# A change to a kernel

A Trainium2 kernel in raw Bass. Each change is traced through the code before it is run; then its result is given, and at the end why.

## The inputs

From the reference program:

~~~python
kernel_name = 'mk_flamingo_gated_d2_seqx_r8_46d15c'
~~~

The reference program's inputs, by name, type and shape:

~~~text
x: float32 [2, 256, 128]
ctx_1024: float32 [2, 512, 128]
mask_1x1xSxS2_bk0: bool [1, 1, 256, 512]
mask_BxSxS2_bk1: bool [2, 256, 512]
g_xattn: float32 [2]
g_ffn: float32 [2]
L0_xattn_Wq: float32 [128, 128]
L0_xattn_bq: float32 [128]
L0_xattn_Wk: float32 [128, 128]
L0_xattn_bk: float32 [128]
L0_xattn_Wv: float32 [128, 128]
L0_xattn_bv: float32 [128]
L0_xattn_Wo: float32 [128, 128]
L0_xattn_bo: float32 [128]
L0_ffn_weight: float32 [128, 128]
L1_xattn_W_Q: float32 [1024, 128]
L1_xattn_b_Q: float32 [1024]
L1_xattn_W_K: float32 [1024, 128]
L1_xattn_b_K: float32 [1024]
L1_xattn_W_V: float32 [1024, 128]
L1_xattn_b_V: float32 [1024]
L1_xattn_W_out: float32 [128, 1024]
L1_xattn_b_out: float32 [128]
L1_ffn_Wg: float32 [128, 32]
L1_ffn_W1: float32 [32, 128, 64]
L1_ffn_W2: float32 [32, 64, 128]
L1_ffn_W3: float32 [32, 128, 64]
L1_ffn_Ws1: float32 [128, 128]
L1_ffn_Ws2: float32 [128, 128]
L1_ffn_Ws3: float32 [128, 128]
~~~

## The kernel

This version passes the check below. Parts that the changes do not touch are left out, as marked.

~~~python
import concourse.bass as bass
from concourse import mybir
from contextlib import ExitStack
F32 = mybir.dt.float32
F32R = mybir.dt.float32r
BF16 = mybir.dt.bfloat16
U8 = mybir.dt.uint8
ALU = mybir.AluOpType
ACT = mybir.ActivationFunctionType
X = mybir.AxisListType.X
P = 128
B, SQ, SK = 2, 256, 512
TOK = B * SQ
NT = TOK // P
NC = B * SK // P
NQ = SQ // P
NK = SK // P
LN_EPS = 1e-5
COL, NCOLS = {}, 0
# ... lines 20 to 23 left out
EXPERTS, HID, TOP = 32, 64, 4
CAP = 4 * TOK * TOP // EXPERTS
PAIRS = EXPERTS // 2
HALVES = PAIRS + 1
# ... lines 28 to 31 left out
NKQ = 3
class Block:
    def __init__(self, m, layer, b, g, first):
        self.m, self.layer, self.b, self.g, self.first = m, layer, b, g, first
        self.heads, self.width, self.depth = ((4, 32, 8), (2, 64, 64))[layer]
        self.groups = (4, 8)[layer]
# ... lines 38 to 41 left out
        self.copy_at = self.mix_at + (2 if layer == 1 and not last else 1)
        self.out_at = self.copy_at + 1
def make_blocks():
    blocks, first = [], 0
    for layer in range(2):
        for b in range(B):
            for g in range((4, 8)[layer]):
                blocks.append(Block(len(blocks), layer, b, g, first))
                first = blocks[-1].end
# ... lines 51 to 59 stand in the diff
    for k in BLOCKS[8:]:
        plan.setdefault(k.first - 13, []).append(("k", k.m))
        plan.setdefault(k.first - 11, []).append(("q", k.m))
    for n, name in enumerate(("kn", "qn", "v0")):
        plan.setdefault(LN01_AT + 7 + n, []).append((name, 1))
    for two in range(8):
        for half in range(2):
            plan.setdefault(BLOCKS[8 + 2 * two].first - 4 + 4 * half, []).append(("v1", two, half))
    plan.setdefault(18, []).append(("turn_fw",))
    plan.setdefault(LN01_AT + 5, []).append(("ln", 0, 1))
    for b in range(B):
        for o, job in ((3, ("ln", 1, b)), (5, ("rotate", b)), (9, ("turn_xq", b)), (11, ("ffn", b)),
                       (15, ("ln", 2, b))):
            plan.setdefault(Y_DONE[0, b] + o, []).append(job)
    after = {}
# ... lines 75 to 81 stand in the diff
    place, count = {}, [0, 0]
    for j in order:
        i = 1 if j in last else number[j] % 2
        place[j] = (i, count[i])
        count[i] += 1
    highs, count = {}, 0
    for j in order:
        if j[0] in ("k", "q", "kn", "qn"):
            count += 1
            highs[j] = count
    return before, plan, after, number, place, highs
BEFORE, PLAN, AFTER, NUMBER, PLACE, HIGHS = make_plan()
# ... lines 94 to 99 stand in the diff
                    [("ctx", 0), ("ctx", 1)] + [("w1", g) for g in range(8)] + [("ctx", 2), ("ctx", 3)]))
EXPERT_PIECES = (slice(0, 6), slice(6, 12), slice(12, HALVES))
PIECES_FROM = 14
VALUES_AT = {4: (0, (0, 1, 2, 3)), 20: (1, (0,)), 22: (1, (1,)), 29: (1, (2,)), 37: (1, (3,))}
def mixes(k):
    return k.b + 1 if k.layer == 0 else k.m - 5
# ... lines 106 to 112 left out
def build(nc, a, out):
    ctx = ExitStack()
    with ctx:
        def sb(name, shape, dt=F32):
            return ctx.enter_context(nc.sbuf_tensor(name, shape, dt))
        def sem(name):
            return ctx.enter_context(nc.semaphore(name))
        bank = [ctx.enter_context(nc.psum_tensor(f"bank{i}", [P, 512], F32)) for i in range(8)]
        score_bank = bank[0:2]
# ... lines 122 to 128 stand in the diff
        lo_k, lo_q = cols[:, COL["lo_k"]], cols[:, COL["lo_q"]]
        lo_gate, gates = cols[:, COL["lo_gate"]], cols[:, COL["gates"]]
        bq00, bk00 = cols[:, COL["bq00"]], cols[:, COL["bk00"]]
        bq0, bk0, bv0, bq1, bk1, bv1 = (cols[:, COL[n]] for n in ("bq0", "bk0", "bv0", "bq1", "bk1", "bv1"))
        neg_half = cols[:, COL["neg_half"]]
        tanh_g = sb("tanh_g", [P, 4])
        warm = sb("warm", [P, 1])
        x_sb = sb("x_sb", [P, NT, P])
        xn = sb("xn", [P, NT, P])
        xnT = sb("xnT", [P, 2, TOK])
        x1_high = sb("x1_high", [P, TOK], F32R)
        x1_low = sb("x1_low", [P, TOK], F32R)
# ... lines 141 to 144 left out
        tmp = sb("tmp", [P, NQ, P])
# ... lines 146 to 160 left out
        we3 = shared[:, 0:HALVES * P].rearrange("p (e c) -> p e c", e=HALVES)
        parts = sb("parts", [P, 6144], F32R)
# ... lines 163 to 165 left out
        gateT = parts[:, 4096:4608]
        minus_bq0 = sb("minus_bq0", [P, 1])
        minus_bk0 = sb("minus_bk0", [P, 1])
        bo0 = sb("bo0", [P, P])
        w1_flat = sb("w1_flat", [P, 8 * 3 * P])
        w1_full = w1_flat[:, :].rearrange("p (g i c) -> p g i c", g=8, i=3)
        we1 = w1_flat[:, 0:HALVES * P].rearrange("p (e c) -> p e c", e=HALVES)
        w1_early = sb("w1_early", [P, 4, 2, 3, P], F32R)
# ... lines 174 to 176 left out
        bo1 = sb("bo1", [P, P])
        mask1 = sb("mask1", [P, B, NQ, SK], BF16)
        k1_high = sb("k1_high", [P, NKQ, SK], F32R)
        k1_low = sb("k1_low", [P, 2, SK], F32R)
        q1_split = sb("q1_split", [P, 2, 2, SQ], F32R)
        k1_both = sb("k1_both", [P, NKQ, 2, SK], F32R)
        high_k, high_q = k1_high[:, 2, :], x1_high[:, 0:SQ]
        q1 = sb("q1", [P, NKQ, 2, 2, SQ], F32R)
        q1_high, q1_both = q1[:, :, :, 0, :], q1[:, :, :, 1, :]
        small = sb("small", [P, 5 * P])
        fw, fq, fwT = (small[:, P * i:P * i + P] for i in range(3))
# ... lines 188 to 193 left out
        wg = sb("wg", [P, EXPERTS])
        we2 = sb("we2", [P, HALVES, P])
# ... lines 196 to 201 left out
        room = sb("room", [P, NQ])
        sel_b = sb("sel_b", [P, NT, EXPERTS], BF16)
        ex, sc, above, equal, run, sel, kept = (small[:, 64 * i:64 * i + 64].rearrange("p (t e) -> p t e", t=NQ) for i in range(7))
        wgt = small[:, 4 * P - 64:5 * P - 64].rearrange("p (t i e) -> p t i e", t=NQ, i=2)
# ... lines 206 to 212 stand in the diff
            return (w1_early if g < 4 else w1_late)[:, g % 4, n, :, :]
# ... lines 214 to 222 stand in the diff
        tanh_ready = sem("tanh_ready")
        fw_ready = sem("fw_ready")
        dve_step = sem("dve_step")
        var_ready = sem("var_ready")
# ... lines 227 to 229 left out
        scored = sem("scored")
        maxed = sem("maxed")
# ... lines 232 to 235 left out
        copied = [sem("copied0"), sem("copied1")]
        mixed = sem("mixed")
        mix_copied = sem("mix_copied")
        projected_out = sem("projected_out")
        job_done = sem("job_done")
        job_free = [sem("job_free0"), sem("job_free1")]
        half_done = sem("half_done")
# ... lines 243 to 250 left out
        x1_high_ready = sem("x1_high_ready")
# ... lines 252 to 254 left out
        y_used = sem("y_used")
# ... lines 256 to 258 left out
        spread_ready = sem("spread_ready")
        wgt_ready = sem("wgt_ready")
        gate_copied = sem("gate_copied")
        gateT_ready = sem("gateT_ready")
        u_ready = sem("u_ready")
        v_ready = sem("v_ready")
        g_ready = sem("g_ready")
# ... lines 266 to 271 stand in the diff
        def ln_tiles(n, b):
# ... lines 273 to 278 stand in the diff
        staged_q = nc.dram_tensor("staged_q", (B, P, 4, SQ), F32R, kind="Internal").ap()
        block = ctx.enter_context(nc.Block())
        @block.sync
        def _(sp):
            sp.dma_start(x_sb[:, 0:NQ, :], a["x"][:, 0:NQ, :]).then_inc(ld["x0"], 16)
            sp.dma_start(ctxT[:, 0:SK], a["ctxT"][:, 0:SK]).then_inc(ld["ctx0"], 16)
            sp.dma_start(m0_u8[:, :, :], a["mask0"]).then_inc(ld["m0"], 16)
            sp.dma_start(w0T[:, :, :], a["w0T"]).then_inc(ld["w0"], 16)
            sp.dma_start(x_sb[:, NQ:NT, :], a["x"][:, NQ:NT, :]).then_inc(ld["x1"], 16)
            sp.dma_start(ctxT[:, SK:2 * SK], a["ctxT"][:, SK:2 * SK]).then_inc(ld["ctx1"], 16)
            sp.dma_start(bo0[:, :], a["L0_xattn_bo"].partition_broadcast(P)).then_inc(ld["bo0"], 16)
            sp.dma_start(fw[:, :], a["L0_ffn_weight"]).then_inc(ld["fw"], 16)
            sp.dma_start(had[:, :], a["hadamard"]).then_inc(ld["had"], 16)
            def stage_k0(b):
                sp.wait_ge(*freed(("kn", b)))
# ... lines 294 to 335 left out
            def stack_k(k):
                i, s = k.m % 2, k.m % NKQ
                sp.wait_ge(*freed(("k", k.m)))
                sp.wait_ge(scored, BLOCKS[k.m - NKQ].end)
                for h in range(2):
                    sp.dma_start(k1_both[own[h], s, h, :].bitcast(F32), k1_low[own[h], i, :].bitcast(F32)).then_inc(k_stacked[s], 16)
                    sp.dma_start(k1_both[own[1 - h], s, h, :].bitcast(F32), k1_high[own[h], s, :].bitcast(F32)).then_inc(k_stacked[s], 16)
            def stack_q(k):
                i, s = k.m % 2, k.m % NKQ
                sp.wait_ge(*freed(("q", k.m)))
                sp.wait_ge(scored, BLOCKS[k.m - NKQ].end)
                for h in range(2):
                    sp.dma_start(q1[own[h], s, h, :, :].bitcast(F32),
                                 q1_split[own[h], i, 0, :].bitcast(F32).unsqueeze(1).to_broadcast([64, 2, SQ])).then_inc(q_stacked[s], 16)
                    sp.dma_start(q1_both[own[1 - h], s, h, :].bitcast(F32),
                                 q1_split[own[h], i, 1, :].bitcast(F32)).then_inc(q_stacked[s], 16)
            for t in sorted(PLAN):
                for j in PLAN[t]:
                    if j[0] in ("k", "q") and BLOCKS[j[1]].layer == 1:
# ... lines 355 to 366 stand in the diff
                             x_sb[:, NQ * b:NQ * b + NQ, :]).then_inc(stored, 16)
            sp.wait_ge(stored, 16 * B)
        @block.gpsimd
        def _(pool):
            late = [0]
            def publish_late(ins):
                late[0] += 1
                ins.then_inc(late_ready, 1)
                pool.wait_ge(late_ready, late[0])
            def rstd_of(n, b):
                pool.wait_ge(var_ready, LN[n, b] + 1)
                ts = ln_tiles(n, b)
                cols = slice(ts[0], ts[-1] + 1)
                pool.tensor_tensor(rstd[:, cols], veps[:, cols], neg_half[:, cols], ALU.pow).then_inc(rstd_ready, 1)
            def norm(u):
                pool.wait_ge(recipped, u + 1)
                p = probs[:, u % NP, :]
                pool.tensor_scalar(p, p, rsum[:, u % NCOL:u % NCOL + 1], 1.0, ALU.mult, ALU.mult).then_inc(normed, 1)
            splits = [0]
            def split(high, low, full, ready):
                splits[0] += 1
                pool.tensor_scalar(high, full, 1.0, 1.0, ALU.mult, ALU.mult).then_inc(split_step, 1)
                pool.wait_ge(split_step, splits[0])
                pool.tensor_tensor(low, full, high.bitcast(F32), ALU.subtract).then_inc(ready, 1)
            def split_part(what, n):
                if what == "ctx":
                    if n % 2 == 0:
                        pool.wait_ge(ld[f"ctx{n // 2}"], 16)
                    c = slice(n * SQ, (n + 1) * SQ)
                    split(ctx_high[:, c], ctx_low[:, c], ctxT[:, c], ctx_split)
                else:
                    pool.wait_ge(ld["w1"], 16)
# ... lines 399 to 404 stand in the diff
            rstd_of(0, 0)
            pool.wait_ge(ld["m0"], 16)
            pool.tensor_scalar(mask0[:, :, :], m0_u8[:, :, :], FAR, -FAR, ALU.mult, ALU.add).then_inc(mask_ready[0], 1)
            publish_late(pool.memset(q0[:, 1:4, :, :].bitcast(F32), 0.0))
# ... lines 409 to 411 left out
            def values(b, g):
                if b:
                    pool.wait_ge(mixed, g + 1)
                pool.wait_ge(*freed(("v0", b)))
                cols_of = [x[:, :, :].rearrange("p k (h j c) -> p k h j c", h=4, j=4)[:, :, :, g, :] for x in (val[:, g, :, :], v_flat)]
                pool.tensor_scalar(cols_of[0], cols_of[1], 1.0, 1.0, ALU.mult, ALU.mult).then_inc(val_ready, 1)
            for t in range(-LEAD, TOTAL):
                if 0 <= t + LEAD - 3 < TOTAL:
                    norm(t + LEAD - 3)
                if t in VALUES_AT:
                    b, groups = VALUES_AT[t]
                    for g in groups:
# ... lines 424 to 429 stand in the diff
                    if t == Y_DONE[0, b] + 1:
                        rstd_of(1, b)
                    if t == Y_DONE[0, b] + 13:
                        rstd_of(2, b)
                if t == Y_DONE[1, 0] + 2:
                    rstd_of(3, 0)
                if t >= 12 and t % 2 == 0 and t < 12 + 2 * B * NQ:
                    pool.wait_ge(ld["m1"], 16)
                    b, i = divmod((t - 12) // 2, NQ)
                    pool.tensor_scalar(mask1[:, b, i, :], m1_u8[:, b, i, :], -FAR, 0.0, ALU.mult,
                                       ALU.add).then_inc(mask_ready[1], 1)
                if t == TOTAL // 2 + 8:
                    pool.wait_ge(normed, t + LEAD - 2)
                    publish_late(pool.memset(ones32[:, :], 1.0))
                    publish_late(pool.memset(ones_b[:, :], 1.0))
                    publish_late(pool.affine_select(out=before_b[:, :], in_=ones_b[:, :], compare_op=ALU.is_gt,
# ... lines 446 to 452 stand in the diff
            act.dma_start(cols[:, :], a["cols"]).then_inc(ld["cols"], 16)
            act.dma_start(ident[:, :], a["ident"]).then_inc(ld["ident"], 16)
            def exp(u):
                act.wait_ge(maxed, u + 1)
# ... lines 457 to 463 left out
            def copy_turned(u):
                k, h, qt = unit(u)
                act.wait_ge(turned, u + 1)
                if k.m >= 2:
                    act.wait_ge(mixed, k.m - 1)
                act.activation(probsT[:, k.m % 2, h, :, qt * P:qt * P + P],
                               turn_bank[u % 2][:, :].rearrange("p (k q) -> p k q", q=P),
                               ACT.Copy).then_inc(copied[u % 2], 1)
# ... lines 472 to 478 left out
            def job(j):
# ... lines 480 to 484 left out
                if name in ("k", "q"):
                    k = BLOCKS[j[1]]
                    cols = SK if name == "k" else SQ
                    i, row = k.m % 2, slice(k.g, k.g + 1)
                    if k.layer == 0:
                        high, sign, bias = ((high_q, lo_q, minus_bq0), (high_k, lo_k, minus_bk0))[name == "k"]
                        act.wait_ge(minus_ready, 2)
                        act.activation(high, job_bank[:, 0:cols], ACT.Identity, bias=bias[:, 0:1],
                                       scale=sign[:, 0:1]).then_inc(high_ready, 1)
                        return
                    bias = (bq1, bk1)[name == "k"]
                    if name == "k":
                        act.wait_ge(scored, BLOCKS[k.m - NKQ].end)
                        high = k1_high[:, k.m % NKQ, :]
                    else:
# ... lines 500 to 503 left out
                        high = q1_split[:, i, 0, :]
                    act.activation(high, job_bank[:, 0:cols], ACT.Identity, bias=bias[:, row]).then_inc(high_ready, 1)
                elif name == "kn":
                    act.activation(k1_high[:, j[1], :], job_bank[:, :], ACT.Identity, bias=bk0[:, 0:1]).then_inc(high_ready, 1)
                elif name == "qn":
                    act.activation(q1_split[:, j[1], 0, :], job_bank[:, 0:SQ], ACT.Identity, bias=bq0[:, 0:1]).then_inc(high_ready, 1)
                elif name == "ln":
                    ts = ln_tiles(*j[1:])
# ... lines 512 to 517 stand in the diff
                    act.activation(xh[:, :, :].rearrange("p t c -> p (t c)"), job_bank[:, 0:SQ], ACT.Copy).then_inc(free, 1)
                elif name == "turn_fw":
                    act.activation(fwT[:, :], job_bank[:, 0:P], ACT.Copy).then_inc(free, 1)
                elif name == "turn_xq":
                    act.activation(xqT[:, :], job_bank[:, 0:SQ], ACT.Copy).then_inc(free, 1)
                elif name == "logits":
                    act.wait_ge(lmax_ready, j[1] + 1)
                    for t in range(NQ):
                        ins = act.activation(ex[:, t, :], job_bank[:, t * EXPERTS:(t + 1) * EXPERTS], ACT.Exp,
                                             bias=lg[:, t:t + 1], accum_out=ls[:, t:t + 1])
                        ins.then_inc(*((free, 1) if t == NQ - 1 else (half_done, 1)))
                elif name == "turn_gate":
                    act.activation(gate_full[:, :], job_bank[0:2 * EXPERTS, 0:SQ], ACT.Copy).then_inc(gate_copied, 1)
                    act.activation(gate_hi[:, :], job_bank[0:2 * EXPERTS, 0:SQ], ACT.Copy).then_inc(free, 1)
            act.wait_ge(warm_ready, 1)
            act.activation(warm[:, :], warm[:, :], ACT.Exp)
            act.wait_ge(ld["cols"], 16)
            for j in BEFORE:
                job(j)
            act.activation(tanh_g[:, :], gates[:, :], ACT.Tanh).then_inc(tanh_ready, 1)
            def attend(t):
                for k in BLOCKS:
                    if t == k.copy_at and (k.layer or k.g == 3):
                        mix_copy(k)
                for j in PLAN.get(t - 1, ()):
                    job(j)
                if 0 <= t + LEAD - 2 < TOTAL:
                    exp(t + LEAD - 2)
                if 0 <= t - 1 < TOTAL and on_act(t - 1):
# ... lines 547 to 572 stand in the diff
            def step(ins):
                steps[0] += 1
                ins.then_inc(dve_step, 1)
                dve.wait_ge(dve_step, steps[0])
            def steps_of(instructions):
                for ins in instructions:
                    steps[0] += 1
                    ins.then_inc(dve_step, 1)
                dve.wait_ge(dve_step, steps[0])
            def ln_stats(n, b):
# ... lines 583 to 585 left out
                cols = slice(ts[0], ts[-1] + 1)
                dve.tensor_scalar(veps[:, cols], mv[:, cols, 1], LN_EPS, None, ALU.add).then_inc(var_ready, 1)
            def ln_norm(n, b):
                dve.wait_ge(rstd_ready, LN[n, b] + 1)
                for t in ln_tiles(n, b):
                    dve.tensor_scalar(xn[:, t, :], x_sb[:, t, :], mv[:, t, 0:1], rstd[:, t:t + 1],
# ... lines 592 to 598 stand in the diff
                dve.scalar_tensor_tensor(out=x, in0=y, scalar=tanh_g[:, gate:gate + 1], in1=x,
                                         op0=ALU.mult, op1=ALU.add).then_inc(y_used, 1)
                dve.wait_ge(y_used, 2 * layer + b + 1)
            def mask_max(u):
                k, h, qt = unit(u)
                dve.wait_ge(scored, u + 1)
# ... lines 605 to 608 left out
                dve.tensor_tensor_reduce(out=masked[:, u % NS, :], in0=score_bank[u % 2][:, :], in1=mask,
                                         scale=-float(k.depth) ** -0.5, scalar=3.0e38, op0=ALU.add, op1=ALU.min,
                                         accum_out=neg_max[:, c:c + 1]).then_inc(maxed, 1)
# ... lines 612 to 617 left out
            def copy_turned(u):
                k, h, qt = unit(u)
                dve.wait_ge(turned, u + 1)
                if k.m >= 2:
                    dve.wait_ge(mixed, k.m - 1)
                dve.tensor_copy(probsT[:, k.m % 2, h, :, qt * P:qt * P + P],
                                turn_bank[u % 2][:, :].rearrange("p (k q) -> p k q", q=P)).then_inc(copied[u % 2], 1)
            def job(j):
                name, n = j[0], NUMBER[j]
                job_bank, free = job_banks[PLACE[j][0]], job_free[PLACE[j][0]]
                if name == "v0":
                    dve.wait_ge(job_done, n + 1)
# ... lines 630 to 632 left out
                elif name in ("kn", "qn"):
                    dve.wait_ge(high_ready, HIGHS[j])
                    if name == "kn":
                        low, bank_in, bias, high = k1_low[:, j[1], :], job_bank[:, :], bk0, k1_high[:, j[1], :]
                    else:
                        low, bank_in, bias, high = q1_split[:, j[1], 1, :], job_bank[:, 0:SQ], bq0, q1_split[:, j[1], 0, :]
                    dve.scalar_tensor_tensor(out=low, in0=bank_in, scalar=bias[:, 0:1], in1=high.bitcast(F32),
                                             op0=ALU.add, op1=ALU.subtract).then_inc(free, 1)
                elif name == "v1":
                    two, half = j[1:]
                    dve.wait_ge(job_done, n + 1)
                    if two >= 1:
# ... lines 645 to 652 stand in the diff
                    k = BLOCKS[j[1]]
                    i, row = k.m % 2, slice(k.g, k.g + 1)
                    if k.layer == 0:
                        dve.wait_ge(high_ready, HIGHS[j])
                        if name == "k":
                            dve.scalar_tensor_tensor(out=k0[:, 0, :], in0=job_bank[:, :], scalar=bk00[:, 0:1], in1=high_k.bitcast(F32),
                                                     op0=ALU.add, op1=ALU.add).then_inc(free, 1)
                            return
                        for h in range(4):
                            r = slice(32 * h, 32 * h + 32)
                            ins = dve.scalar_tensor_tensor(out=q0[r, 0, h, :], in0=job_bank[r, 0:SQ], scalar=bq00[r, 0:1],
                                                           in1=high_q[r, :].bitcast(F32), op0=ALU.add, op1=ALU.add)
                            ins.then_inc(q0_ready if h < 3 else free, 1)
                        return
                    dve.wait_ge(high_ready, HIGHS[j])
                    if name == "k":
# ... lines 669 to 672 left out
                        low, bank_in, bias, high = k1_low[:, i, :], job_bank[:, :], bk1, k1_high[:, k.m % NKQ, :]
                    else:
# ... lines 675 to 678 left out
                        low, bank_in, bias, high = q1_split[:, i, 1, :], job_bank[:, 0:SQ], bq1, q1_split[:, i, 0, :]
# ... lines 680 to 795 left out
            for t in range(-LEAD, EXPERTS_AT):
# ... lines 797 to 804 left out
                if 0 <= t - 1 < TOTAL and not on_act(t - 1):
                    copy_turned(t - 1)
                if t in (11, 12, 13):
                    ternary(t - 11)
                if t == LN01_AT:
                    dve.wait_ge(ld["x1"], 16)
                    ln_stats(0, 1)
                if t == LN01_AT + 2:
                    ln_norm(0, 1)
# ... lines 814 to 838 stand in the diff
                for t, src in enumerate(tiles):
                    ins = pe.transpose(dst[0:rows, t * P:t * P + P], src, ident[:, :])
                return ins
            def three(dst, high, low, moving_high, moving_low):
                pe.matmul(dst, high, moving_high, start=True, stop=False)
                pe.matmul(dst, high, moving_low, start=False, stop=False)
                return pe.matmul(dst, low, moving_high, start=False, stop=True)
            def job(j):
# ... lines 847 to 850 left out
                if name in ("k", "q"):
                    k = BLOCKS[j[1]]
                    if k.layer == 1:
                        pe.wait_ge(w1_split, k.g + 1)
                        high, low = (w1_part(n, k.g)[:, 0 if name == "q" else 1, :] for n in range(2))
                        if name == "q":
                            pe.wait_ge(*freed(("ln", 2, k.b)))
                            c = slice(k.b * SQ, k.b * SQ + SQ)
                            ins = three(job_bank[:, 0:SQ], high, low, x1_high[:, c], x1_low[:, c])
                        else:
                            pe.wait_ge(ctx_split, 2 * k.b + 2)
                            c = slice(k.b * SK, k.b * SK + SK)
                            ins = three(job_bank[:, :], high, low, ctx_high[:, c], ctx_low[:, c])
# ... lines 864 to 866 left out
                    if name == "q":
                        pe.wait_ge(*freed(("ln", 0, 0)))
                        ins = pe.matmul(job_bank[:, 0:SQ], w00T[:, 0, :], xnT[:, 0, 0:SQ], start=True, stop=True)
# ... lines 870 to 961 left out
            def mix(k):
# ... lines 963 to 977 left out
                for i in range(NK):
                    for h in range(k.heads):
                        ins = pe.matmul(mix_bank[w * h:w * h + w, 0:SQ], v[:, i, w * h:w * h + w],
                                        probsT[:, k.m % 2, h, i, :], start=(first and i == 0), stop=(last and i == NK - 1))
                ins.then_inc(mixed, 1)
            def project_out(k):
# ... lines 984 to 989 left out
                for t in range(NQ):
                    c = k.b * SQ + t * P
                    ins = pe.matmul(y_bank[:, c:c + P], mixT[:, n % 2, t * P:t * P + P],
# ... lines 993 to 996 left out
            for j in BEFORE:
                if j[0] == "ln":
                    pe.wait_ge(ld["ident"], 16)
                job(j)
            def attend(t):
                if 0 <= t + LEAD < TOTAL:
                    scores(t + LEAD)
                for j in PLAN.get(t, ()):
                    job(j)
                for k in BLOCKS:
                    if t == k.mix_at:
                        mix(k)
                    if t == k.out_at and (k.layer or k.g == 3):
                        project_out(k)
                if 0 <= t < TOTAL:
# ... lines 1012 to 1057 stand in the diff
    new["x"] = f["x"].reshape(NT, P, P).transpose(1, 0, 2)
    new["ctxT"] = f["ctx_1024"].reshape(B * SK, P).T
    new["mask0"] = f["mask_1x1xSxS2_bk0"].reshape(NQ, P, SK).transpose(1, 0, 2)
    new["mask1"] = f["mask_BxSxS2_bk1"].reshape(B, NQ, P, SK).transpose(2, 0, 1, 3)
    w00T = np.empty((P, 2, P), np.float32)
    for i, n in enumerate(("L0_xattn_Wq", "L0_xattn_Wk")):
# ... lines 1064 to 1071 left out
    w1 = np.empty((P, 8, 3, P), np.float32)
# ... lines 1073 to 1081 left out
    cols = np.zeros((P, NCOLS), np.float32)
# ... lines 1083 to 1097 left out
    had = np.array([[1.0]])
    while had.shape[0] < P:
        had = np.block([[had, had], [had, -had]])
# ... lines 1101 to 1120 left out
~~~

## The check

Each version is built for the chip and then run in the instruction-level simulator with its race detector on. The run must end, and the outputs must be finite and agree with the reference within bounds. A version can fail by a data race, a semaphore race, a deadlock, NaN or inf, wrong values, a read of memory that it has not written, or a refusal by the build. The simulator fills memory that was never written with NaN and refuses most reads of bytes that still belong to an earlier tile. The race detector takes semaphore waits and drains, with what follows from them, as order. Queue order serves between TensorE's matmuls and transposes, except in the row-tile case below; on another engine it does not order a compute instruction's write after an earlier compute instruction's read, whatever the distance. It also counts as data races, when nothing orders them, two engines on one PSUM bank and 32-partition quadrant, reads included; two matmuls from different row tiles of one tiling mode into one bank and quadrant; and two Pool instructions in which different Q7 cores both read or both write the same 16 partitions, the cores being counted from each operand's start partition. A wait on an engine's compute instruction covers its earlier compute instructions. Most reads of SBUF or PSUM bytes last written under another tensor's name are refused, padding included.

## Change 1, to the kernel above

~~~diff
--- before.py
+++ after.py
@@ -51,9 +51,14 @@
     return blocks
 BLOCKS = make_blocks()
 TOTAL = BLOCKS[-1].end
-EXPERTS_AT = TOTAL + 2
+EXPERTS_AT = TOTAL - 1
+QUADS = PAIRS // 2
+STEPS = QUADS + 1
 LN01_AT = 6
 Y_DONE = {(k.layer, k.b): k.out_at + 1 for k in BLOCKS if k.g == k.groups - 1}
+LATE_JOBS = {"ln": 3, "logits": 5, "rank": 10, "turn_gate": 11}
+LATE_ROUTER = {0: (0, 1), 2: (3,), 5: (6,), 7: (8,), 8: (9,), 9: (10,), 10: (12,), 12: (14,)}
+TANH_FROM = (Y_DONE[1, 1] + LATE_JOBS["logits"] + 1 - EXPERTS_AT) // 2 + 1
 def make_plan():
     before = [("k", 0), ("kn", 0), ("ln", 0, 0), ("q", 0), ("qn", 0)]
     plan = {1: [("v0", 0)]}
@@ -75,7 +80,10 @@
     for o, name in ((4, "ln"), (6, "logits"), (11, "rank"), (13, "turn_gate")):
         for b in range(B):
             job = (name, 3, b) if name == "ln" else (name, b)
-            (after if b else plan).setdefault(Y_DONE[1, b] + o, []).append(job)
+            if b:
+                after.setdefault(Y_DONE[1, b] + LATE_JOBS[name], []).append(job)
+            else:
+                plan.setdefault(Y_DONE[1, b] + o, []).append(job)
     order = before + [j for t in sorted(plan) for j in plan[t]] + [j for o in sorted(after) for j in after[o]]
     number = {j: n for n, j in enumerate(order)}
     last = [j for o in after for j in after[o]]
@@ -94,6 +102,8 @@
 MORE_ON_ACT = (36, 46, 48, 68, 70, 78, 80, 102, 110, 112)
 SPREAD_STEP = 8
 SPREAD_AT = [122 + i for i in range(EXPERTS // SPREAD_STEP)]
+WEIGHTS_AT = dict(zip((90, 93, 96, 99, 102, 106, 109, 112, 115, 118, 122, 123, 124, 125, 126, 127), range(16)))
+WEIGHTS_LATER = {0: (16, 17, 18, 19), 1: (20, 21), 2: (22, 23), 3: (24, 25, 26)}
 def on_act(u):
     return u % 2 == 1 or u in MORE_ON_ACT
 SPLIT_AT = dict(zip((22, 32, 42, 49, 54, 58, 62, 66, 70, 74, 77, 80),
@@ -122,7 +132,7 @@
         turn_bank = bank[2:4]
         mix_bank, y_bank = bank[4], bank[7]
         job_banks = bank[5:7]
-        u_bank, v_bank, g_bank, moe_bank = bank[0:2], bank[2:4], bank[5], (bank[4], bank[7])
+        u_bank, v_bank, g_bank, moe_bank = (bank[0], bank[2]), (bank[1], bank[3]), bank[5], (bank[4], bank[7])
         ident = sb("ident", [P, P])
         had = sb("had", [P, P])
         cols = sb("cols", [P, NCOLS])
@@ -206,7 +216,8 @@
         ones32 = sb("ones32", [P, EXPERTS])
         ones_b = sb("ones_b", [P, P], BF16)
         before_b = sb("before_b", [P, P], BF16)
-        gate_hi = x1_low[0:2 * EXPERTS, 0:SQ]
+        early = w1_early[:, :, :, :, :].rearrange("p g n i c -> p (g n i c)")
+        gate_hi = early[0:2 * EXPERTS, 2816:3072]
         gate_full = xqT[0:2 * EXPERTS, :]
         spread = ctx_parts[:, :, :].rearrange("p n c -> p (n c)").rearrange("p (e h) -> p e h", h=HID)
         def w1_part(n, g):
@@ -214,9 +225,23 @@
         def w1_values(n, g):
             return (w1_early if g < 4 else w1_late)[:, g % 4:g % 4 + 2, n, 2, :]
         flat = probsT[:, :, :, :, :].rearrange("p a h k q -> p (a h k q)")
-        silu, prod, hidT = (flat[:, 2 * SQ * i:2 * SQ * (i + 1)].rearrange("p (i t) -> p i t", i=2) for i in range(3))
+        silu, prod, hidT = (flat[:, c:c + 4 * SQ].rearrange("p (i t) -> p i t", i=2) for c in (2048, 3072, 6144))
+        q1_flat = q1[:, :, :, :, :].rearrange("p s h n q -> p (s h n q)")
+        hid_high, hid_low = (q1_flat[:, 4 * SQ * i:4 * SQ * (i + 1)].rearrange("p (i t) -> p i t", i=2) for i in range(2))
+        yT = tmp[:, :, :].rearrange("p t c -> p (t c)")
+        k_flat = k1_both[:, :, :, :].rearrange("p s h k -> p (s h k)")
+        h_flat = k1_high[:, :, :].rearrange("p s k -> p (s k)")
+        l_flat = k1_low[:, :, :].rearrange("p i k -> p (i k)")
+        homes = ([parts[:, c:c + 512] for c in (3072, 3584, 4608, 5120, 5632)] + [early[:, c:c + 512] for c in range(0, 2560, 512)]
+                 + [parts[:, c:c + 512] for c in range(0, 3072, 512)] + [k_flat[:, c:c + 512] for c in range(0, 3072, 512)]
+                 + [h_flat[:, c:c + 512] for c in range(0, 1024, 512)] + [l_flat[:, c:c + 256] for c in range(0, 768, 256)])
+        def expert_part(low, which, p):
+            d, i = divmod(p, 2)
+            home = homes[3 * d + which]
+            c = (256 if p < PAIRS else 128) * low + i * P
+            return home[:, c:c + P]
         ld = {n: sem("ld_" + n) for n in (
-            "x0", "x1", "ctx0", "ctx1", "cols", "ident", "had", "w00", "w0", "bo0", "m0", "w1", "bo1", "m1", "fw", "wg", "moe")}
+            "x0", "x1", "ctx0", "ctx1", "cols", "ident", "had", "w00", "w0", "bo0", "m0", "w1", "bo1", "m1", "fw", "wg", "moe0", "moe1", "moe2")}
         late_ready = sem("late_ready")
         warm_ready = sem("warm_ready")
         mask_ready = [sem("mask0_ready"), sem("mask1_ready")]
@@ -266,6 +291,12 @@
         silu_ready = sem("silu_ready")
         prod_ready = sem("prod_ready")
         hid_ready = sem("hid_ready")
+        high_hid_ready = sem("high_hid_ready")
+        low_hid_ready = sem("low_hid_ready")
+        last_low_ready = sem("last_low_ready")
+        weights_split = sem("weights_split")
+        yT_ready = sem("yT_ready")
+        y_turned = sem("y_turned")
         down_done = sem("down_done")
         stored = sem("stored")
         LN = {(0, 0): 0, (0, 1): 1, (1, 0): 2, (2, 0): 3, (1, 1): 4, (2, 1): 5, (3, 0): 6, (3, 1): 7}
@@ -273,6 +304,9 @@
             return range(NQ * b, NQ * b + NQ)
         def xn_count(n, b):
             return NQ * (LN[n, b] + 1)
+        def jobs_done(groups):
+            return 1 + max(n for j, n in NUMBER.items() if (j[0] in ("k", "q") and j[1] - 16 in groups)
+                           or (j[0] == "v1" and 2 * j[1] - 8 in groups))
         def freed(job):
             return job_free[PLACE[job][0]], PLACE[job][1] + 1
         staged_k = nc.dram_tensor("staged_k", (B, P, 4, SK), F32R, kind="Internal").ap()
@@ -355,12 +389,12 @@
                         (stack_k if j[0] == "k" else stack_q)(BLOCKS[j[1]])
                         n = j[1] - PIECES_FROM
                         if j[0] == "q" and 0 <= n < 9:
-                            w, name, part = (we1, we3, we2)[n // 3], ("we1", "we3", "we2")[n // 3], EXPERT_PIECES[n % 3]
+                            w, name, part = (we1, we3, we2)[n % 3], ("we1", "we3", "we2")[n % 3], EXPERT_PIECES[n // 3]
                             sp.wait_ge(projected_out, B)
                             sp.wait_ge(ctx_split, 2 * B)
                             sp.wait_ge(w1_split, 8)
                             sp.wait_ge(mask_ready[1], B * NQ)
-                            sp.dma_start(w[:, part, :], a[name][:, part, :]).then_inc(ld["moe"], 16)
+                            sp.dma_start(w[:, part, :], a[name][:, part, :]).then_inc(ld[f"moe{n // 3}"], 16)
             for b in range(B):
                 sp.wait_ge(y_used, 5 + b)
                 sp.dma_start(out.rearrange("b (t p) d -> p b t d", p=P)[:, b, :, :],
@@ -399,6 +433,29 @@
                     if n == 4:
                         pool.wait_ge(scored, TOTAL // 2)
                     split(w1_part(0, n), w1_part(1, n), w1_full[:, n, :, :], w1_split)
+            def split_weights(n):
+                d, which = divmod(n, 3)
+                pool.wait_ge(ld[f"moe{d // 3}"], 48)
+                if n < 5:
+                    pool.wait_ge(scored, TOTAL // 2)
+                elif n < 10:
+                    pool.wait_ge(job_done, jobs_done(range(4)))
+                elif n < 16:
+                    pool.wait_ge(job_done, jobs_done(range(8)))
+                else:
+                    pool.wait_ge(scored, TOTAL)
+                w = (we1, we3, we2)[which][:, 2 * d:min(2 * d + 2, HALVES), :].rearrange("p e c -> p (e c)")
+                half = w.shape[-1]
+                split(homes[n][:, 0:half], homes[n][:, half:2 * half], w, weights_split)
+            def low_hid(e):
+                if e == 2 * STEPS - 1:
+                    return
+                cols = 2 * SQ if e % STEPS < QUADS else SQ
+                pool.wait_ge(high_hid_ready, e + 1)
+                if e >= 2:
+                    pool.wait_ge(down_done, e - 1)
+                pool.tensor_tensor(hid_low[:, e % 2, 0:cols], hidT[:, e % 2, 0:cols], hid_high[:, e % 2, 0:cols].bitcast(F32),
+                                   ALU.subtract).then_inc(low_hid_ready, 1)
             pool.memset(warm[:, :], 0.0).then_inc(warm_ready, 1)
             publish_late(pool.memset(q0[:, 0, :, :].bitcast(F32), 0.0))
             pool.wait_ge(ld["cols"], 16)
@@ -424,6 +481,8 @@
                         values(b, g)
                 if t in SPLIT_AT:
                     split_part(*SPLIT_AT[t])
+                if t in WEIGHTS_AT:
+                    split_weights(WEIGHTS_AT[t])
                 if t == LN01_AT + 1:
                     rstd_of(0, 1)
                 for b in range(B):
@@ -446,7 +505,12 @@
                                                     fill=0.0, base=0, pattern=[[1, P]], channel_multiplier=-1))
                     pool.wait_ge(scored, TOTAL // 2)
                     publish_late(pool.memset(gateT[64:P, :].bitcast(F32), 0.0))
-            rstd_of(3, 1)
+            for e in range(2 * STEPS):
+                for n in WEIGHTS_LATER.get(e, ()):
+                    split_weights(n)
+                if e == 2:
+                    rstd_of(3, 1)
+                low_hid(e)
         @block.scalar
         def _(act):
             act.dma_start(w00T[:, :, :], a["w00T"]).then_inc(ld["w00"], 16)
@@ -512,6 +576,9 @@
                     c = slice(ts[0] * P, (ts[-1] + 1) * P)
                     if j[1] == 2:
                         act.activation(x1_high[:, c], job_bank[:, 0:SQ], ACT.Copy).then_inc(x1_high_ready, 1)
+                    elif j[1] == 3:
+                        act.activation(xnT[:, 0, c], job_bank[:, 0:SQ], ACT.Copy).then_inc(half_done, 1)
+                        act.activation(x1_high[:, c], job_bank[:, 0:SQ], ACT.Copy).then_inc(x1_high_ready, 1)
                     else:
                         act.activation(xnT[:, j[1] % 3, c], job_bank[:, 0:SQ], ACT.Copy).then_inc(free, 1)
                 elif name == "rotate":
@@ -547,26 +614,41 @@
                     copy_turned(t - 1)
             for t in range(-LEAD, EXPERTS_AT):
                 attend(t)
-                if t in SPREAD_AT:
-                    act.wait_ge(job_done, NUMBER["v1", 7, 1] + 1)
-                    e = SPREAD_AT.index(t) * SPREAD_STEP
-                    for half in range(2):
-                        rows, c = slice(EXPERTS * half, EXPERTS * (half + 1)), EXPERTS * half + e
-                        act.activation(spread[rows, e:e + SPREAD_STEP, :],
-                                       ident[rows, c:c + SPREAD_STEP].unsqueeze(2).to_broadcast([EXPERTS, SPREAD_STEP, HID]),
-                                       ACT.Copy).then_inc(spread_ready, 1)
+                if t == EXPERTS_AT - 1:
+                    act.activation(warm[:, :], warm[:, :], ACT.Silu)
+            def high_hid(e):
+                cols = 2 * SQ if e % STEPS < QUADS else SQ
+                act.wait_ge(hid_ready, e + 1)
+                if e >= 2:
+                    act.wait_ge(down_done, e - 1)
+                act.activation(hid_high[:, e % 2, 0:cols], hidT[:, e % 2, 0:cols], ACT.Copy).then_inc(high_hid_ready, 1)
+            def copy_y(b):
+                act.wait_ge(down_done, (b + 1) * STEPS)
+                if b:
+                    act.wait_ge(y_turned, b)
+                act.activation(yT, moe_bank[b][:, 0:SQ], ACT.Copy).then_inc(yT_ready, 1)
             for b in range(B):
                 for p in range(HALVES):
-                    n = b * HALVES + p
+                    e, n = b * STEPS + p // 2, b * HALVES + p
                     if b == 0:
                         attend(EXPERTS_AT + p)
-                    act.wait_ge(u_ready, n + 1)
-                    if n >= 2:
-                        act.wait_ge(hid_ready, n - 1)
-                    act.activation(silu[:, n % 2, :], u_bank[n % 2][:, 0:SQ], ACT.Silu).then_inc(silu_ready, 1)
-                    if b == 0:
-                        for j in AFTER.get(EXPERTS_AT + p - 1, ()):
-                            job(j)
+                    if p % 2 == 0:
+                        wide = 2 * SQ if p < PAIRS else SQ
+                        act.wait_ge(u_ready, e + 1)
+                        if e >= 2:
+                            act.wait_ge(hid_ready, e - 1)
+                        if e < TANH_FROM:
+                            act.activation(silu[:, e % 2, 0:wide], u_bank[e % 2][:, 0:wide], ACT.Silu).then_inc(silu_ready, 1)
+                        else:
+                            act.activation(silu[:, e % 2, 0:wide], u_bank[e % 2][:, 0:wide], ACT.Tanh, scale=0.5).then_inc(silu_ready, 1)
+                        if e >= 1:
+                            high_hid(e - 1)
+                    for j in AFTER.get(EXPERTS_AT + n - 1, ()):
+                        job(j)
+                    if n == HALVES + 4:
+                        copy_y(0)
+            high_hid(2 * STEPS - 1)
+            copy_y(1)
         @block.vector
         def _(dve):
             steps = [0]
@@ -592,7 +674,7 @@
                                       ALU.subtract, ALU.mult).then_inc(xn_ready, 1)
             def add_y(layer, b, bias, gate):
                 x = x_sb[:, NQ * b:NQ * b + NQ, :]
-                y = (moe_bank[b][:, 0:SQ] if layer == 2 else y_bank[:, b * SQ:b * SQ + SQ]).rearrange("p (t c) -> p t c", c=P)
+                y = (job_banks[1][:, 0:SQ] if layer == 2 else y_bank[:, b * SQ:b * SQ + SQ]).rearrange("p (t c) -> p t c", c=P)
                 if bias is not None:
                     step(dve.tensor_tensor(tmp[:, :, :], y, bias[:, :].unsqueeze(1).to_broadcast([P, NQ, P]), ALU.add))
                     y = tmp[:, :, :]
@@ -645,8 +727,8 @@
                         dve.wait_ge(mixed, 8 if two < NV1 else 8 + 2 * (two - NV1 + 1))
                     dve.tensor_copy(val1[:, two % NV1, 2 * half:2 * half + 2, :],
                                     job_bank[:, :].rearrange("p (k c) -> p k c", k=2)).then_inc(free, 1)
-                elif name == "ln" and j[1] == 2:
-                    dve.wait_ge(x1_high_ready, j[2] + 1)
+                elif name == "ln" and j[1] >= 2:
+                    dve.wait_ge(x1_high_ready, 2 * (j[1] - 2) + j[2] + 1)
                     c = slice(j[2] * SQ, (j[2] + 1) * SQ)
                     dve.tensor_tensor(x1_low[:, c], job_bank[:, 0:SQ], x1_high[:, c].bitcast(F32), ALU.subtract).then_inc(free, 1)
                 elif name in ("k", "q"):
@@ -814,25 +896,53 @@
                 for b in range(B):
                     feed_forward(b, t - Y_DONE[0, b])
                 router(0, t - Y_DONE[1, 0])
+                if t in SPREAD_AT:
+                    dve.wait_ge(job_done, NUMBER["v1", 7, 1] + 1)
+                    first = SPREAD_AT.index(t) * SPREAD_STEP
+                    for half in range(2):
+                        rows, c = slice(EXPERTS * half, EXPERTS * (half + 1)), EXPERTS * half + first
+                        dve.tensor_copy(spread[rows, first:first + SPREAD_STEP, :],
+                                        ident[rows, c:c + SPREAD_STEP].unsqueeze(2).to_broadcast([EXPERTS, SPREAD_STEP, HID])
+                                        ).then_inc(spread_ready, 1)
+            def gate_hidden(e):
+                i, cols = e % 2, 2 * SQ if e % STEPS < QUADS else SQ
+                u, v, s, p, hid = u_bank[i][:, 0:cols], v_bank[i][:, 0:cols], silu[:, i, 0:cols], prod[:, i, 0:cols], hidT[:, i, 0:cols]
+                dve.wait_ge(silu_ready, e + 1)
+                if e >= TANH_FROM:
+                    step(dve.scalar_tensor_tensor(out=s, in0=s, scalar=1.0, in1=u, op0=ALU.add, op1=ALU.mult))
+                dve.wait_ge(v_ready, e + 1)
+                scale = 0.5 if e >= TANH_FROM else 1.0
+                if e >= 2:
+                    dve.wait_ge(low_hid_ready, e - 1)
+                if cols == SQ:
+                    dve.scalar_tensor_tensor(out=hid, in0=v, scalar=scale, in1=s, op0=ALU.mult, op1=ALU.mult).then_inc(hid_ready, 1)
+                    return
+                step(dve.scalar_tensor_tensor(out=p, in0=v, scalar=scale, in1=s, op0=ALU.mult, op1=ALU.mult))
+                dve.wait_ge(g_ready, e + 1 - e // STEPS)
+                dve.tensor_tensor(hid, g_bank[:, 0:cols], p, ALU.mult).then_inc(hid_ready, 1)
             for b in range(B):
                 for p in range(HALVES):
-                    n = b * HALVES + p
-                    i = n % 2
-                    dve.wait_ge(silu_ready, n + 1)
-                    dve.wait_ge(v_ready, n + 1)
-                    if n >= 2:
-                        dve.wait_ge(down_done, n - 1)
-                    if p < PAIRS:
-                        dve.tensor_tensor(prod[:, i, :], v_bank[i][:, 0:SQ], silu[:, i, :], ALU.mult).then_inc(prod_ready, 1)
-                        dve.wait_ge(g_ready, b * PAIRS + p + 1)
-                        dve.wait_ge(prod_ready, b * PAIRS + p + 1)
-                        dve.tensor_tensor(hidT[:, i, :], g_bank[:, 0:SQ], prod[:, i, :], ALU.mult).then_inc(hid_ready, 1)
-                    else:
-                        dve.tensor_tensor(hidT[:, i, :], v_bank[i][:, 0:SQ], silu[:, i, :], ALU.mult).then_inc(hid_ready, 1)
+                    e, n = b * STEPS + p // 2, b * HALVES + p
+                    if p % 2 or p == PAIRS:
+                        gate_hidden(e)
+                    for j in AFTER.get(EXPERTS_AT + n - 1, ()):
+                        job(j)
+                    for o in LATE_ROUTER.get(EXPERTS_AT + n - Y_DONE[1, 1], ()):
+                        router(1, o)
                     if b == 0:
-                        router(1, EXPERTS_AT + p - Y_DONE[1, 1])
-                dve.wait_ge(down_done, (b + 1) * HALVES)
-                add_y(2, b, None, 3)
+                        t = EXPERTS_AT + p
+                        if 0 <= t - 1 < TOTAL and not on_act(t - 1):
+                            copy_turned(t - 1)
+                    if n == HALVES + 5:
+                        dve.wait_ge(y_turned, 1)
+                        add_y(2, 0, None, 3)
+            e = 2 * STEPS - 1
+            dve.wait_ge(high_hid_ready, e + 1)
+            dve.wait_ge(down_done, e - 1)
+            dve.tensor_tensor(hid_low[:, e % 2, 0:SQ], hidT[:, e % 2, 0:SQ], hid_high[:, e % 2, 0:SQ].bitcast(F32),
+                              ALU.subtract).then_inc(last_low_ready, 1)
+            dve.wait_ge(y_turned, 2)
+            add_y(2, 1, None, 3)
         @block.tensor
         def _(pe):
             def turn_tiles(dst, tiles, rows=P):
@@ -1012,46 +1122,83 @@
                     turn(t)
             for t in range(-LEAD, EXPERTS_AT):
                 attend(t)
-            def down(n):
-                b, p = divmod(n, HALVES)
-                pe.wait_ge(hid_ready, n + 1)
-                for t in range(NQ):
-                    ins = pe.matmul(moe_bank[b][:, t * P:t * P + P], hidT[:, n % 2, t * P:t * P + P], we2[:, p, :],
-                                    start=(p == 0 and t == 0), stop=(p == PAIRS), skip_group_check=True)
+            def up(e, which, out, ready):
+                b, d = divmod(e, STEPS)
+                c = slice(b * SQ, b * SQ + SQ)
+                if b == 0:
+                    pe.wait_ge(weights_split, 3 * d + which + 1)
+                if e >= 2:
+                    pe.wait_ge(hid_ready, e - 1)
+                for i, p in enumerate(range(2 * d, min(2 * d + 2, HALVES))):
+                    ins = three(out[e % 2][:, i * SQ:(i + 1) * SQ], expert_part(0, which, p), expert_part(1, which, p),
+                                x1_high[:, c], x1_low[:, c])
+                ins.then_inc(ready, 1)
+            def gates_of(e):
+                b, d = divmod(e, STEPS)
+                pe.wait_ge(gateT_ready, b + 1)
+                if e >= 1:
+                    pe.wait_ge(hid_ready, e)
+                if e == 0:
+                    pe.wait_ge(spread_ready, 2 * len(SPREAD_AT))
+                for i, p in enumerate((2 * d, 2 * d + 1)):
+                    ins = pe.matmul(g_bank[:, i * SQ:(i + 1) * SQ], spread[:, 2 * p:2 * p + 2, :].rearrange("p e h -> p (e h)"),
+                                    gateT[:, b * SQ:b * SQ + SQ], start=True, stop=True)
+                ins.then_inc(g_ready, 1)
+            def down(e):
+                b, d = divmod(e, STEPS)
+                if e == 0:
+                    pe.wait_ge(mix_copied, mixes(BLOCKS[-1]))
+                if d == 0 and b:
+                    pe.wait_ge(y_used, 4)
+                if b == 0:
+                    pe.wait_ge(weights_split, 3 * d + 3)
+                pe.wait_ge(high_hid_ready, e + 1)
+                pe.wait_ge(*((low_hid_ready, e + 1) if e < 2 * STEPS - 1 else (last_low_ready, 1)))
+                y = moe_bank[b][:, 0:SQ]
+                for i, p in enumerate(range(2 * d, min(2 * d + 2, HALVES))):
+                    high, low = (hid[:, e % 2, i * SQ:(i + 1) * SQ] for hid in (hid_high, hid_low))
+                    w_high, w_low = expert_part(0, 2, p), expert_part(1, 2, p)
+                    pe.matmul(y, w_high, high, start=(p == 0), stop=False, skip_group_check=True)
+                    pe.matmul(y, w_low, high, start=False, stop=False, skip_group_check=True)
+                    ins = pe.matmul(y, w_high, low, start=False, stop=(p == PAIRS), skip_group_check=True)
                 ins.then_inc(down_done, 1)
-            pe.wait_ge(maxed, TOTAL)
-            for i in range(2):
-                pe.wait_ge(copied[i], TOTAL // 2)
-            pe.wait_ge(spread_ready, 2 * len(SPREAD_AT))
-            pe.wait_ge(ld["moe"], 16 * 9)
+            def turn_y(b):
+                pe.wait_ge(yT_ready, b + 1)
+                if b:
+                    pe.wait_ge(y_used, 5)
+                turn_tiles(job_banks[1], [tmp[:, t, :] for t in range(NQ)]).then_inc(y_turned, 1)
+            last0 = [j for j in NUMBER if PLACE[j] == (0, max(c for i, c in PLACE.values() if i == 0))][0]
             for b in range(B):
-                xT = xnT[:, 0, b * SQ:b * SQ + SQ]
                 for p in range(HALVES):
-                    n = b * HALVES + p
-                    i = n % 2
+                    e, n = b * STEPS + p // 2, b * HALVES + p
                     if b == 0:
                         attend(EXPERTS_AT + p)
                     if n == 0:
-                        pe.wait_ge(gateT_ready, 1)
-                    if n >= 2:
-                        pe.wait_ge(silu_ready, n - 1)
-                    pe.matmul(u_bank[i][:, 0:SQ], we1[:, p, :], xT, start=True, stop=True).then_inc(u_ready, 1)
-                    if n >= 2:
-                        pe.wait_ge(hid_ready, n - 1)
-                    pe.matmul(v_bank[i][:, 0:SQ], we3[:, p, :], xT, start=True, stop=True).then_inc(v_ready, 1)
-                    if p < PAIRS:
-                        if p == 0:
-                            pe.wait_ge(gateT_ready, b + 1)
-                        if n >= 1:
-                            pe.wait_ge(hid_ready, n)
-                        pe.matmul(g_bank[:, 0:SQ], spread[:, 2 * p:2 * p + 2, :].rearrange("p e h -> p (e h)"),
-                                  gateT[:, b * SQ:b * SQ + SQ], start=True, stop=True).then_inc(g_ready, 1)
-                    if n >= 1:
-                        down(n - 1)
-                    if b == 0:
-                        for j in AFTER.get(EXPERTS_AT + p, ()):
-                            job(j)
-            down(B * HALVES - 1)
+                        pe.wait_ge(maxed, TOTAL)
+                        pe.wait_ge(*freed(("ln", 3, 0)))
+                    if n == 2:
+                        pe.wait_ge(copied[0], TOTAL // 2)
+                    if n == 3:
+                        pe.wait_ge(copied[1], TOTAL // 2)
+                    if p % 2 == 0:
+                        up(e, 0, u_bank, u_ready)
+                    if p % 2 or p == PAIRS:
+                        up(e, 1, v_bank, v_ready)
+                        if p < PAIRS:
+                            if n == 1:
+                                pe.wait_ge(*freed(last0))
+                            gates_of(e)
+                        if e >= 2:
+                            down(e - 2)
+                    if n == HALVES + 5:
+                        turn_y(0)
+                    for j in AFTER.get(EXPERTS_AT + n, ()):
+                        if j == ("ln", 3, 1):
+                            pe.wait_ge(*freed(("logits", 0)))
+                        job(j)
+            down(2 * STEPS - 2)
+            down(2 * STEPS - 1)
+            turn_y(1)
 def lay_out(inputs, np):
     f = {n: np.asarray(v) for n, v in inputs.items()}
     new = {}
~~~

### Trace

1. The hunks, in order.
 - Constants: EXPERTS_AT becomes TOTAL-1; QUADS=8 and STEPS=9; LATE_JOBS, LATE_ROUTER and TANH_FROM are new, and jobs in `after` move earlier.
 - WEIGHTS_AT and WEIGHTS_LATER place 27 weight splits on Pool.
 - Banks: u=(0,2), v=(1,3), g=5, moe=(4,7).
 - `gate_hi` moves into w1_early; silu/prod/hidT are wider views of probsT; hid_high/hid_low lie in q1, yT in tmp, and homes in parts, early, k1_both, k1_high and k1_low.
 - Semaphores: moe0..2 and the hidden, weights and yT ones. The expert DMA order changes.
 - Pool gains split_weights and low_hid. ACT gains high_hid and copy_y, and ln 3 writes x1_high. DVE takes spread and gate_hidden. PE gets up/gates_of/down/turn_y.

2. Sizes. Eight layer-0 blocks of 4 heads×2 tiles give 64 units, and sixteen layer-1 blocks of 2×2 give 64, so TOTAL=128 and EXPERTS_AT=127. homes: 5+5+6+6+2+3=27=3·9. k1_both has 3·2·512=3072 columns (6 homes); k1_high 1536 (1024 used); k1_low 1024 (768 used); early 4·768=3072 (2560 used, gate_hi at 2816..3071). gateT, parts 4096..4607, is skipped. Piece 26 has half=128, matching `128 * low`. Every home is F32R and in bounds.

3. Do homes overwrite live data? Pieces 0-4 wait `scored` 64, after layer 0. Pieces 5-9 (early) wait `job_done, jobs_done(range(4))`, covering k/q of blocks 16..19 and v1 two=4,5, the last users of groups 0..3; the last of these is planned at 104, the Pool piece at 106. Pieces 10-15 wait for all eight groups; v1 (7,1) is at 120, the piece at 122. Pieces 16-26 wait `scored, TOTAL`, after the scores that consumed the stacking DMAs out of k1_high/k1_low. All are behind their readers.

4. gate_hi at early 2816..3071 is group 3's low k and value part. Its last readers are job k 19 and v1 two=5, at most t=104. No home reaches column 2816.

5. Loads: n%3 picks the weight, n//3 the piece, so each moe semaphore gets three DMAs and Pool waits the full 48. d//3 maps steps 0-2, 3-5 and 6-8 to pairs 0-5, 6-11 and 12-16. moe0 is complete after q 16, planned at 85; Pool first needs it at 90.

6. Do the probsT views collide with the last layer-1 mixes? Layer 1 uses heads 0 and 1, columns 0..2047 and 4096..6143. silu 2048..3071, prod 3072..4095 and hidT 6144..7167 lie outside. hid_high is q1 slot 0 and hid_low slot 1; PE waits `maxed, TOTAL` before the first up, so all scores are done.

7. Bank handover. At n=0, u uses bank 0 after `maxed, TOTAL`; bank 1 is first written at n=1. Bank 2 waits copied[0]≥64 at n=2, bank 3 copied[1]≥64 at n=3. DVE's main loop now ends at t=126, so unit 126 is copied in its p=0 trip, and unit 127 (odd) by ACT in attend(128). Bank 5 waits freed(last0). Bank 4 waits the last mix_copied; bank 7 waits y_used 4.

8. Steady loop, e=4. up waits hid_ready 3, so the step-2 readers of u and v are done. ACT silu waits hid_ready 3. DVE waits low_hid_ready 3 before overwriting hidT slot 0; that low follows high_hid(2), so both readers are finished. The same chain covers hid_ready 3, ordering prod's rewrite after DVE's own read of it, which queue order alone would not. high_hid(4) and low_hid(4) wait down_done 3, so down(2) has read the slot. g_ready is e+1 for b=0; at e=9 it is 9, matching the step without gates.

9. Can the chain lock? up(5,1) needs weights_split 17, which Pool reaches in e=0 before low_hid(0). up(8,0) needs 25, from Pool e=3, which needs only low_hid(2) and so down(0) at n=5. rstd_of(3,1) sits at Pool e=2, before low_hid(2). Does the late layer norm depend on low_hid(2)? The printed late offsets suggest Y_DONE[1,1]=132 (mix_at itself is unprinted). Then router offsets 0,1 run at DVE n=5 after gate_hidden(2), which needs only low_hid(0). ln_norm at n=7 needs low_hid(1). No cycle.

10. Late jobs on that count: PE ln n=8, logits n=10, rank n=15, turn_gate n=16. ACT serves ln, logits and turn_gate one trip later. DVE reaches offset 6 at n=10, 8 at n=12, 12 at n=15 and 14 at n=17; gates_of(9) at n=18 needs gateT_ready 2. Each producer precedes its consumer. TANH_FROM=(132+6-127)//2+1=6, while logits' Exp is at ACT n=11, before e=6. Half of (tanh(u/2)+1)·u·v equals silu(u)·v, so the algebra agrees.

11. ln 3: ACT writes xnT and then x1_high, DVE writes x1_low and now gives `free`, one increment per job as before. x1_high_ready thresholds are 3 and 4. up(9) has no own wait for ln(3,1), but PE's logits and later jobs share bank 1 and need that bank freed; the lines 847-850 holding such a wait are left out. The extra `half_done` increments come from ACT; no printed line waits on them.

12. Tail. down runs e-2 for e=2..17, then 16 and 17: 18 increments, as copy_y(1) expects. low_hid(17) is skipped on Pool and done by DVE after down_done 16, under last_low_ready. copy_y(0) writes tmp after down_done 9; the last printed write of tmp is add_y(1,1), earlier in DVE order and behind hid_ready. turn_y(0) uses bank 6 after yT_ready 1, which ACT gives after turn_gate's copies. copy_y(1) waits y_turned 1 and turn_y(1) waits y_used 5. `down` yields [channel, token], and turn_tiles restores token rows for add_y.

13. PSUM flags: the second half's start clears bits over bank 0 or its peer, yet the first half's group is complete, and by the Trainium skill's PSUM page only bits are cleared, not data. The down group has one start at p=0 in its own bank.

14. `warm` is re-read by ACT at t=126; waits on later ACT work that returns to ACT cover the early Exp.

15. No fault stands in the printed lines. The riskiest access is x1_low for batch 1 in up(9), with the hidden bank wait; after it comes the reuse of hidT, closed by `dve.wait_ge(low_hid_ready, e - 1)`. The forecast is a pass, with doubt left for half_done and the hidden router.

Verdict before the run: it passes the check (chance of passing: 73 in 100).

### Result

The version passed the check.

## Why change 1 passed

A near version failed with a semaphore race:

~~~text
SemaphoreRace: PE (I-6146) waits for semaphore $181 low_hid_ready >= 17, which can be met by Pool (I-924) (incremented it to 17) and also by DVE (I-3445) (incremented it to 18): on hardware the wait may pass after either.
~~~

From that version to this one:

~~~diff
--- before.py
+++ after.py
@@ -294,4 +294,5 @@
         high_hid_ready = sem("high_hid_ready")
         low_hid_ready = sem("low_hid_ready")
+        last_low_ready = sem("last_low_ready")
         weights_split = sem("weights_split")
         yT_ready = sem("yT_ready")
@@ -940,5 +941,5 @@
             dve.wait_ge(down_done, e - 1)
             dve.tensor_tensor(hid_low[:, e % 2, 0:SQ], hidT[:, e % 2, 0:SQ], hid_high[:, e % 2, 0:SQ].bitcast(F32),
-                              ALU.subtract).then_inc(low_hid_ready, 1)
+                              ALU.subtract).then_inc(last_low_ready, 1)
             dve.wait_ge(y_turned, 2)
             add_y(2, 1, None, 3)
@@ -1153,5 +1154,5 @@
                     pe.wait_ge(weights_split, 3 * d + 3)
                 pe.wait_ge(high_hid_ready, e + 1)
-                pe.wait_ge(low_hid_ready, e + 1)
+                pe.wait_ge(*((low_hid_ready, e + 1) if e < 2 * STEPS - 1 else (last_low_ready, 1)))
                 y = moe_bank[b][:, 0:SQ]
                 for i, p in enumerate(range(2 * d, min(2 * d + 2, HALVES))):
~~~

The place most easily broken is the tail, where the residual of the last hidden step moves from Pool to DVE. Pool returns at `if e == 2 * STEPS - 1`, so it increments `low_hid_ready` for e=0..16, reaching 17. DVE writes the residual for e=17.

In the near version DVE also incremented `low_hid_ready`. Before that it waits `high_hid_ready` 18 and `down_done` 16. `down_done` 16 means down(15) finished, and down(15) needed `low_hid_ready` 16 only. Pool's low_hid(16) waits `high_hid_ready` 17 and `down_done` 15. Neither waits on the other, so with the count at 16 either engine can raise it to 17. PE's wait in down(16), `low_hid_ready` >= 17, could pass on DVE's increment before Pool had written `hid_low` slot 0. That slot would then still hold step 14's residual. The message names exactly these three: PE, Pool and DVE.

Here DVE increments `last_low_ready`, and PE selects it by `if e < 2 * STEPS - 1 else (last_low_ready, 1)`. Each of these two semaphores has one incrementing engine. The deciding rule, that one wait must not be satisfiable by either of two engines' unordered increments, comes from the message and the stated check.

On a chip. No chip run of this version is shown, and a pass in the simulator leaves that open.

The trace in hindsight. The forecast was right. Step 12 came closest: it records DVE's residual "under last_low_ready", but never asks why `low_hid_ready` could not serve, so the main risk is passed over.

Step 11: "share bank 1" is false; `job_banks[1]` is bank[6], as step 12 has it.

The doubt in steps 11 and 15 about up(9) did not need the hidden bank wait. up(9) waits `hid_ready` 8, from gate_hidden(7) at DVE n=15. DVE's ln(3,1) job is at n=9 on the inferred Y_DONE, so that wait covers it.

Steps 9 and 10 rest on the inferred Y_DONE of 132 and left-out router lines. The pass settles the half_done and router doubts in the simulator only.

To carry over. When a change moves the last iteration's producer to another engine, check whether both engines increment one semaphore and, for each consumer's wait, whether every increment it does not count is ordered after that wait or after the increments it counts. If one is ordered after neither, the consumer's threshold can be met by the wrong one.
